# A change to a kernel

A Trainium2 kernel in Tile for eight cores. Each change is traced through the code before it is run; then its result is given, and at the end why.

## The inputs

From the reference program:

~~~python
kernel_name = 'mk_xattn_ffn_d1_seqx_r8_4cc2b4'
~~~

The reference program's inputs, by name, type and shape, before any split over the cores:

~~~text
x: bfloat16 [64, 128, 128]
ctx_1024: bfloat16 [64, 77, 128]
L0_xattn_W_ih: bfloat16 [512, 256]
L0_xattn_W_hh: bfloat16 [512, 128]
L0_xattn_b_ih: bfloat16 [512]
L0_xattn_b_hh: bfloat16 [512]
L0_xattn_Wq: bfloat16 [128, 128]
L0_xattn_Wout: bfloat16 [128, 256]
L0_xattn_b_out: bfloat16 [128]
L0_ffn_gate_w: bfloat16 [8, 128]
L0_ffn_gate_b: bfloat16 [8]
L0_ffn_expert_w: bfloat16 [8, 128, 128]
L0_ffn_expert_b: bfloat16 [8, 128]
~~~

## The kernel

This version passes the check below. Parts that the changes do not touch are left out, as marked.

~~~python
from concourse import bass, mybir
from concourse.libnrt import PhysicalAddress, get_dma_mask_from_physical, ultra_logical_to_physical_nc
from concourse.masks import make_identity
BF = mybir.dt.bfloat16
F32 = mybir.dt.float32
I32 = mybir.dt.int32
U32 = mybir.dt.uint32
AF = mybir.ActivationFunctionType
OP = mybir.AluOpType
AX = mybir.AxisListType
ET = mybir.EngineType
NCORE = 8
B = 8
T = 128
D = 128
S = 77
NE = 8
NS = 2
NB = B // NS
NK = 4
HT = T // 2
IBLK = 42
RB = 7
GIDX = (1, 0, 2, 3)
SCORE_LIMIT = 64.0
PERIOD = 2622
LAG = 296
FILL = (2250, 2022)
OFF = dict(PA=0, AF=200, AI=281, DA=406, DS=606, A2=823, DH=1014, DM=988, PK=1263, PW=1371,
           AE=1542, PZ=1797, DR=1949, DSC=2166, A4=2367)
def input_shard_spec():
    r = ("core_a", "core_b", "hbm")
    return {"x": (r, None, None), "ctx_1024": (r, None, None)}
def kernel(tc, ins, outs):
# ... lines 35 to 42 left out
    with tc.sbuf_pool(name="const", bufs=1) as cp:
        x_tok = cp.tile([128, NK, 2, D], BF, name="x_tok")
        ctx_tok = cp.tile([S, B, D], BF, name="ctx_tok")
        wih_n = cp.tile([128, 4, 256], BF, name="wih_n")
        whh_n = cp.tile([128, 4, 128], BF, name="whh_n")
        wq_n = cp.tile([128, 128], BF, name="wq_n")
        wout_n = cp.tile([128, 256], BF, name="wout_n")
        brow = cp.tile([128, 4, 128], BF, name="brow")
        bo_bc = cp.tile([S, 128], BF, name="bo_bc")
        ew_n = cp.tile([128, NE, 128], BF, name="ew_n")
        ebT = cp.tile([128, NE], BF, name="ebT")
        ew_z = cp.tile([128, NE, 128], BF, name="ew_z")
        gw_n = cp.tile([NE, 128], BF, name="gw_n")
        gb_bc = cp.tile([B, NE], BF, name="gb_bc")
        warm = cp.tile([128, 1], F32, name="warm")
# ... lines 58 to 64 left out
        order.__enter__()
        nc.gpsimd.memset(brow[:], 0.0)
        nc.sync.dma_start(out=wq_n[:], in_=wq[:, :])
        nc.sync.dma_start(out=wout_n[:], in_=wout[:, :])
        nc.sync.dma_start(out=brow[0:1, :, :], in_=bih.rearrange("(o g n) -> o g n", o=1, g=4))
        nc.sync.dma_start(out=brow[1:2, :, :], in_=bhh.rearrange("(o g n) -> o g n", o=1, g=4))
        nc.sync.dma_start(out=whh_n[:], in_=whh.rearrange("(g p) k -> p g k", p=128))
        nc.sync.dma_start(out=bo_bc[:], in_=bout.rearrange("(o n) -> o n", o=1).to_broadcast((S, 128)))
        nc.sync.dma_start(out=ew_n[:], in_=ew.rearrange("e o d -> o e d"))
        nc.sync.dma_start(out=gw_n[:], in_=gw[:, :])
        nc.sync.dma_start(out=gb_bc[:], in_=gb.rearrange("(o n) -> o n", o=1).to_broadcast((B, NE)))
        nc.sync.dma_start(out=ebT[:], in_=eb.rearrange("e o -> o e"))
        busy = cp.tile([128, 512], BF, name="busy")
# ... lines 78 to 80 left out
        ident = cp.tile([128, 128], BF, name="ident")
        make_identity(nc, ident[:])
        ones_w = cp.tile([128, IBLK * NB], BF, name="ones_w")
        nc.vector.memset(ones_w[:], 0.0)
        nc.vector.memset(ones_w[0:2, :], 1.0)
        ones = cp.tile([128, 128], BF, name="ones")
        nc.vector.memset(ones[:], 1.0)
        KT = cp.tile([128, B, 128], BF, name="KT")
        nc.gpsimd.memset(KT[:, :, S:], 0.0)
        V = cp.tile([128, B, 128], BF, name="V")
        nc.gpsimd.memset(V[64:128], 0.0)
        zones = cp.tile([128, 128], BF, name="zones")
        nc.vector.memset(zones[:], 0.0)
        nc.vector.memset(zones[:S, :], 1.0)
        half = cp.tile([128, B], F32, name="half")
        nc.vector.memset(half[:], -0.5)
        TT = [cp.tile([128, 12 * NB + 8], F32, name=f"TT{s}") for s in range(NS)]
        RZ = [cp.tile([128, NB, 2], F32, name=f"RZ{s}") for s in range(NS)]
        d1 = [TT[s][:, 0:4 * NB] for s in range(NS)]
        d0 = [TT[s][:, 4 * NB:8 * NB] for s in range(NS)]
        for s in range(NS):
            nc.gpsimd.memset(TT[s][:], 0.0)
            nc.gpsimd.memset(RZ[s][:], 0.0)
            v1 = d1[s].rearrange("p (j q) -> p j q", q=4)
            v0 = d0[s].rearrange("p (j q) -> p j q", q=4)
            nc.gpsimd.memset(v1[:, :, 1], 1.0)
            nc.gpsimd.memset(v0[:, :, 1], 1.0)
            nc.gpsimd.memset(v0[:, :, 3], 0.5)
        xT = cp.tile([128, B, T], BF, name="xT")
        wx = cp.tile([128, 4, 128], BF, name="wx")
        wa = cp.tile([128, 4, 128], BF, name="wa")
        wh = cp.tile([128, 4, 128], BF, name="wh")
        woc = cp.tile([128, 128], BF, name="woc")
        woh = cp.tile([128, 128], BF, name="woh")
        ctxT = cp.tile([128, B, S], BF, name="ctxT")
        ewT = cp.tile([128, NE, 128], BF, name="ewT")
        gwT = cp.tile([128, NE], F32, name="gwT")
        attnT = cp.tile([128, NK, 2, 2, HT], BF, name="attnT")
        unsafe = cp.tile([1, 1], I32, name="unsafe")
        def ln_stats(src, tag, mid=None):
            st = cp.tile([128, B, 6], F32, name="st" + tag)
            mv = cp.tile([128, B, 2], F32, name="mv" + tag)
            ve = cp.tile([128, B], F32, name="ve" + tag)
            rs = cp.tile([128, B], F32, name="rs" + tag)
            for q in range(2):
# ... lines 126 to 131 left out
                nc.vector.tensor_scalar_add(ve[:, cs], mv[:, cs, 1], 1e-5)
                nc.gpsimd.tensor_tensor(out=rs[:, cs], in0=ve[:, cs], in1=half[:, cs], op=OP.pow)
                if mid and q == 0:
                    mid()
# ... lines 136 to 139 left out
        if True:
            GF = [gpool.tile([128, T, NB], F32, name=f"GF{s}") for s in range(NS)]
            GB = [gpool.tile([128, 512], F32, name=f"GI{s}") for s in range(NS)]
            GI = [GB[s][:, 0:IBLK * 3 * NB].rearrange("p (c k b) -> p c k b", k=3, b=NB) for s in range(NS)]
            xp = [GF[s][:].rearrange("p t b -> p (t b)").rearrange("p (j d) -> p j d", d=D) for s in range(NS)]
            def mm(o, l, r, start=False):
                return nc.tensor.matmul(o, l, r, start=start, stop=True, skip_group_check=True)
            def xs(s, t0, n):
                return xT[:, s * NB:(s + 1) * NB, t0:t0 + n].rearrange("p b t -> p t b")
            def refill(s, g, q):
                k = q % 3
                t0 = g * RB
                c0 = t0 % IBLK
                n = min(RB, T - t0)
                dst = GI[s][:, c0:c0 + n, k, :]
                if q < 3:
                    mm(dst, wx[:, GIDX[1 + k], :], xs(s, t0, n), start=(g + q == 0))
                else:
                    mm(dst, brow[:, GIDX[1 + k], :], ones_w[:, 0:n * NB])
            def fill_f(s, q, part):
                dst = GF[s][:, 32 * q:32 * q + 32, :]
                if part == 0:
                    mm(dst, wx[:, 1, :], xs(s, 32 * q, 32), start=(q == 0))
                else:
                    mm(dst, brow[:, 1, :], ones_w[:, 0:128])
            with tc.psum_pool(name="pp", bufs=1) as pp:
                pd = pp.tile([128, 512], F32, name="tx")
                for _ in range(9):
                    nc.tensor.matmul(pd[:], busy[:, 0:128], busy[:])
                xh = cp.tile([128, B, D], BF, name="xh")
                mv1, rs1 = ln_stats(lambda j: x3[:, j, :], "a", lambda: nc.vector.tensor_scalar_mul(wih_n[:, 2, :], wih_n[:, 2, :], 2.0))
                pw_ = pp.tile([128, 8, 128], BF, name="tw")
# ... lines 172 to 176 left out
                for h in range(2):
                    p = pp.tile([128, 4, 128], BF, name=f"tc{h}")
                    for i in range(4):
                        nc.tensor.transpose(p[:, i, :S], ctx_tok[:, 4 * h + i, :], ident[:S, :S])
                    pc.append(p)
                nc.scalar.copy(ctxT[:, 0:4, :], pc[0][:, :, :S])
                nc.scalar.copy(wx[:], pw_[:, 0:4, :])
                nc.scalar.copy(ctxT[:, 4:8, :], pc[1][:, :, :S])
                nc.scalar.mul(brow[0:2, 2, :], brow[0:2, 2, :], 2.0)
                def norm_x(s):
                    for j in range(4 * s, 4 * s + 4):
                        nc.vector.tensor_scalar(out=xh[:, j, :], in0=x3[:, j, :], scalar1=mv1[:, j, 0:1],
                                                scalar2=rs1[:, j:j + 1], op0=OP.subtract, op1=OP.mult)
                def norm_t(s):
                    p = pp.tile([128, 4, 128], BF, name="tx")
                    for i in range(4):
                        nc.tensor.transpose(p[:, i, :], xh[:, 4 * s + i, :], ident[:])
                    nc.scalar.copy(xT[:, 4 * s:4 * s + 4, :].rearrange("p (k h) (t w) -> p k w h t", h=2, w=2),
                                   p[:].rearrange("p (k w) (h t) -> p k w h t", k=2, h=2))
                def fill(s):
                    fill_f(s, 0, 0)
                    fill_f(s, 0, 1)
                    for g in range(2):
                        for q in range(6):
                            refill(s, g, q)
                def kmat(h):
                    pk = pp.tile([128, 4, S], F32, name=f"tc{h}")
                    nc.tensor.matmul(pk[:], wq_n[:], ctxT[:, 4 * h:4 * h + 4, :])
                    nc.scalar.mul(KT[:, 4 * h:4 * h + 4, :S], pk[:], 0.5)
                def vmat(h):
                    pv = pp.tile([S, 4, 128], F32, name=f"tc{h}")
                    for i in range(4):
                        nc.tensor.matmul(pv[:, i, :], ctxT[:, 4 * h + i, :], woc[:], start=(i == 0), stop=True, skip_group_check=True)
                    nc.vector.tensor_tensor(out=V[:S, 4 * h:4 * h + 4, :], in0=pv[:], in1=bo_bc[:].unsqueeze(1).to_broadcast((S, 4, 128)), op=OP.add)
                def warmer(n, name):
                    for _ in range(n):
                        nc.tensor.matmul(pp.tile([128, 512], F32, name=name)[:], busy[:, 0:128], busy[:])
# ... lines 214 to 221 left out
                p = pp.tile([128, 8, 128], BF, name="tw")
                for g in range(4):
                    nc.tensor.transpose(p[:, g, :], whh_n[:, g, :], ident[:])
                for g in range(4):
                    nc.tensor.transpose(p[:, 4 + g, :], wih_n[:, g, 128:256], ident[:])
                nc.scalar.mul(wh[:], p[:, 0:4, :], 0.5)
                vmat(0)
                fill(0)
                norm_t(1)
                vmat(1)
                nc.scalar.copy(wa[:], p[:, 4:8, :])
                fill(1)
                rr = cp.tile([128, B, 2, 2], BF, name="rr")
                rm = cp.tile([128, B, 2, 2], BF, name="rm")
                ones8 = cp.tile([B, 128], F32, name="ones8")
                id8 = cp.tile([B, B], F32, name="id8")
                xb = cp.tile([128, B, D], BF, name="xb")
                x2T = cp.tile([128, B, 2, 128], BF, name="x2T")
                nc.gpsimd.memset(rr[:], 0.0)
                nc.gpsimd.memset(rm[:], 0.0)
                nc.gpsimd.memset(ones8[:], 1.0)
                nc.gpsimd.tensor_copy(id8[:], ident[:B, :B])
                nc.gpsimd.memset(x2T[:], 0.0)
                nc.gpsimd.memset(xb[:], 1.0)
                kneg = cp.tile([128, B, S], BF, name="kneg")
                kabs = cp.tile([128, B, S], BF, name="kabs")
                nc.gpsimd.tensor_scalar(out=kneg[:], in0=KT[:, :, :S], scalar1=-1.0, scalar2=0.0, op0=OP.mult, op1=OP.max)
                nc.gpsimd.tensor_scalar(out=kabs[:], in0=KT[:, :, :S], scalar1=0.0, scalar2=None, op0=OP.max)
                nc.gpsimd.tensor_add(kabs[:], kabs[:], kneg[:])
                ksum = cp.tile([1, B, S], F32, name="ksum")
                kmax = cp.tile([1, 1], F32, name="kmax")
                nc.gpsimd.tensor_reduce(out=ksum[:], in_=kabs[:], axis=AX.C, op=OP.add)
                nc.gpsimd.tensor_reduce(out=kmax[:], in_=ksum[:], axis=AX.XYZWC, op=OP.max)
                nc.gpsimd.tensor_scalar(out=unsafe[:], in0=kmax[:], scalar1=SCORE_LIMIT / 2, scalar2=None, op0=OP.is_gt)
                nc.gpsimd.tensor_tensor(out=ew_z[:], in0=ew_n[:], in1=ew_n[:, :, 0:1].to_broadcast((128, NE, 128)), op=OP.subtract)
                nc.gpsimd.tensor_copy(ew_z[:, :, 0:1], ebT[:].unsqueeze(2))
                order.__exit__(None, None, None)
            with tc.psum_pool(name="sp", bufs=1) as sp:
                P = 4 * NB + 2
                TF = [cp.tile([128, NB], F32, name=f"TF{s}") for s in range(NS)]
                H = [cp.tile([128, NB], BF, name=f"H{s}") for s in range(NS)]
                EX = [cp.tile([128, NB], BF, name=f"E{s}") for s in range(NS)]
                SB = [sp.tile([128, 8, NB], F32, name=f"SB{s}") for s in range(NS)]
                UX = [sp.tile([128, 64], F32, name=f"UB{s}") for s in range(NS)]
                UB = [UX[s][:, 0:4 * NB].rearrange("p (a b) -> p a b", a=4) for s in range(NS)]
                igo = [TT[s][:, 0:3 * P].rearrange("p (g w) -> p g w", g=3)[:, :, 0:4 * NB].rearrange("p g (j q) -> p g j q", q=4)[:, :, :, 0] for s in range(NS)]
                to = [TT[s][:, 2 * P:2 * P + 4 * NB].rearrange("p (j q) -> p j q", q=4)[:, :, 0] for s in range(NS)]
                aslot = [d1[s].rearrange("p (j q) -> p j q", q=4)[:, :, 2] for s in range(NS)]
                cflat = [SB[s][:, 4:8, :].rearrange("p a b -> p (a b)") for s in range(NS)]
                cst = [cflat[s].rearrange("p (j q) -> p j q", q=4)[:, :, 3] for s in range(NS)]
                ug = [UB[s][:, 0:2, :].rearrange("p a b -> p (a b)") for s in range(NS)]
                uv = [ug[s].rearrange("p (j q) -> p j q", q=2) for s in range(NS)]
                yf = [UB[s][:, 2:4, :].rearrange("p a b -> p (a b)") for s in range(NS)]
                yv = [yf[s].rearrange("p (k h q) -> p k h q", q=2, h=2)[:, :, :, 1] for s in range(NS)]
                semA = [tc.alloc_semaphore(f"semA{s}") for s in range(NS)]
                semD = [tc.alloc_semaphore(f"semD{s}") for s in range(NS)]
                semP = [tc.alloc_semaphore(f"semP{s}") for s in range(NS)]
                semC = [tc.alloc_semaphore(f"semC{s}") for s in range(NS)]
                semY = [tc.alloc_semaphore(f"semY{s}") for s in range(NS)]
                cnt = {}
                def inc(ins, sem, key):
                    ins.then_inc(sem, 1)
                    cnt[id(sem)] = cnt.get(id(sem), 0) + 1
                    cnt[key] = cnt[id(sem)]
                def wt(ins, sem, key):
                    return ins.wait_op(sem, cnt[key], "sem-ge")
                def at(j):
                    return attnT[:, j // 2, j % 2, :, :].rearrange("p h t -> p (h t)")
                st2 = cp.tile([128, B, 6], F32, name="st2")
                mv2 = cp.tile([128, B, 2], F32, name="mv2")
                ve2 = cp.tile([128, B], F32, name="ve2")
                rs2 = cp.tile([128, B], F32, name="rs2")
                def stats2(q):
                    js = range(4 * q, 4 * q + 4)
                    ops = [nc.vector.bn_stats(out=st2[:, j, :], in_=xp[j // 4][:, j % 4, :]) for j in js]
                    ops += [nc.vector.bn_aggr(out=mv2[:, j, :], in_=st2[:, j, :]) for j in js]
                    ops.append(nc.vector.tensor_scalar_add(ve2[:, 4 * q:4 * q + 4], mv2[:, 4 * q:4 * q + 4, 1], 1e-5))
                    return ops
                def gi(s, t):
                    return GI[s][:, t % IBLK, :, :]
                def two(ap):
                    return ap.rearrange("p (k h) -> p k h", h=2)
                def stage(name, s, t):
                    h = H[s]
                    A, Dv, Pe = semA[s], semD[s], semP[s]
                    key = (name, s, t)
                    if name == "PA":
                        if t:
                            i3 = gi(s, t)
                            a = attnT[:, 2 * s:2 * s + 2, (t - 1) % 2, :, (t - 1) // 2]
                            i = mm(two(GF[s][:, t, :]), wa[:, 1, :], a)
                            wt(i, A, ("A4", s, t - 1))
                            inc(i, Pe, ("PAF", s, t))
                            for k in range(3):
                                i = mm(two(i3[:, k, :]), wa[:, GIDX[1 + k], :], a)
                            inc(i, Pe, key)
                    elif name == "AF":
                        i = nc.scalar.activation(TF[s][:], GF[s][:, t, :], AF.Tanh, scale=0.5)
                        if t:
                            wt(i, Pe, ("PAF", s, t))
                        inc(i, A, key)
                    elif name == "AI":
                        i = nc.scalar.activation(igo[s], gi(s, t), AF.Tanh, scale=0.5)
                        if t:
                            wt(i, Pe, ("PA", s, t))
                        inc(i, semC[s], key)
                    elif name == "DA":
                        if t:
                            i = nc.vector.scalar_tensor_tensor(out=aslot[s], in0=TF[s][:], scalar=1.0, in1=cst[s], op0=OP.add, op1=OP.mult)
                            wt(i, A, ("AF", s, t))
                        else:
                            i = nc.vector.memset(aslot[s], 0.0)
                        inc(i, semC[s], key)
                    elif name == "DS":
                        i = nc.vector.tensor_tensor_scan(out=cflat[s], data0=d0[s], data1=d1[s], initial=0.0, op0=OP.mult, op1=OP.add)
                        i.wait_op(semC[s], 2 * (t + 1), "sem-ge")
                        inc(i, Dv, key)
                    elif name == "DM":
                        if t + IBLK < T:
                            nc.vector.memset(gi(s, t), 0.0)
                    elif name == "A2":
                        i = nc.scalar.activation(SB[s][:, 2, :], cst[s], AF.Tanh)
                        wt(i, Dv, ("DS", s, t))
                        inc(i, A, key)
                    elif name == "DH":
                        i = nc.vector.scalar_tensor_tensor(out=h[:], in0=to[s], scalar=1.0, in1=SB[s][:, 2, :], op0=OP.add, op1=OP.mult)
                        wt(i, A, ("A2", s, t))
                        inc(i, Dv, key)
                    elif name == "PK":
                        for j in range(NB):
                            i = mm(SB[s][:, 0, j:j + 1], KT[:, s * NB + j, :], h[:, j:j + 1], start=(j == 0))
                            if j == 0:
                                wt(i, Dv, ("DH", s, t))
                        inc(i, Pe, key)
                    elif name == "PW":
                        mm(uv[s][:, :, 1], woh[:], h[:], start=True)
                        if t + 1 < T:
                            i3 = gi(s, t + 1)
                            mm(GF[s][:, t + 1, :], wh[:, 1, :], h[:])
                            for k in range(3):
                                mm(i3[:, k, :], wh[:, GIDX[1 + k], :], h[:])
                    elif name == "AE":
                        i = nc.scalar.activation(EX[s][:], SB[s][:, 0, :], AF.Exp)
                        wt(i, Pe, ("PK", s, t))
                        inc(i, A, key)
                    elif name == "PZ":
                        i = mm(SB[s][:, 1, :], zones[:], EX[s][:])
                        wt(i, A, ("AE", s, t))
                        inc(i, Pe, ("PZZ", s, t))
                        for j in range(NB):
                            i = mm(uv[s][:, j, 0:1], V[:, s * NB + j, :], EX[s][:, j:j + 1])
                        inc(i, semY[s], key)
                    elif name == "DR":
                        i = nc.vector.reciprocal(out=RZ[s][:, :, 1], in_=SB[s][:, 1, :])
                        wt(i, Pe, ("PZZ", s, t))
                        inc(i, semY[s], key)
                    elif name == "DSC":
                        i = nc.vector.tensor_tensor_scan(out=yf[s], data0=RZ[s][:].rearrange("p a b -> p (a b)"), data1=ug[s],
                                                         initial=0.0, op0=OP.mult, op1=OP.add)
                        i.wait_op(semY[s], 2 * (t + 1), "sem-ge")
                        inc(i, Dv, key)
                    elif name == "A4":
                        i = nc.scalar.activation(attnT[:, 2 * s:2 * s + 2, t % 2, :, t // 2], yv[s], AF.Tanh)
                        wt(i, Dv, ("DSC", s, t))
                        inc(i, A, key)
                ev = []
                for t in range(T):
                    for s in range(NS):
                        for k, o in OFF.items():
                            ev.append((t * PERIOD + s * (LAG - 190 if k == "DM" else LAG) + o, k, s, t))
                for s in range(NS):
                    early = [("FI", (s, g), q) for g in range(2, IBLK // RB) for q in range(6)]
                    early += [("FF", (s, q), part) for q in range(1, 4) for part in range(2)]
                    for n, e in enumerate(early):
                        ev.append(((1 + n) * PERIOD + s * LAG + FILL[s],) + e)
                    for g in range(IBLK // RB, (T + RB - 1) // RB):
                        for q in range(6):
                            ev.append(((g * RB - IBLK + RB + 2 + q) * PERIOD + s * LAG + FILL[s], "FI", (s, g), q))
                last = (T - 1) * PERIOD
                ev.append((last + 1950, "X0", 0, 0))
                ev.append((last + 2700, "XA", 0, 0))
                ev.append((last + LAG + 1950, "X0", 1, 0))
                ev.sort(key=lambda e: e[0])
                done = {}
                every_tile = []
                with tc.tile_critical(name="recurrence", done=done):
                    for _, k, a_, b_ in ev:
                        if k == "FI":
                            refill(a_[0], a_[1], b_)
                        elif k == "FF":
                            fill_f(a_[0], a_[1], b_)
                        elif k == "X0":
                            inc(mm(xp[a_], ident[:], x_tok[:, 2 * a_:2 * a_ + 2, :, :], start=True), semP[1], ("X0", a_))
                        elif k == "XA":
                            for j in range(4):
                                i = mm(xp[0][:, j, :], at(j), ident[:])
                                if j == 0:
                                    wt(i, semA[0], ("A4", 0, T - 1))
                            inc(i, semP[1], ("XA", 0))
                        else:
                            stage(k, a_, b_)
                    for s in range(NS):
                        every_tile += [attnT, TT[s], TF[s], EX[s], SB[s], UX[s], GF[s], H[s], RZ[s], GB[s]]
                    done[(semP[1], cnt[id(semP[1])])] = [GF[0], GF[1], x_tok, ident]
                    every_tile += [KT, zones, wa, xT, wx, brow, ones_w, wh, woh, V]
                    done[(semA[1], cnt[id(semA[1])])] = every_tile
        redo = nc.values_load(unsafe[0:1, 0:1], min_val=0, max_val=1)
        with tc.If(redo > 0):
            with tc.psum_pool(name="rp", bufs=1) as rp:
                hs = cp.tile([128, B], BF, name="hs")
                ats = cp.tile([128, B], BF, name="ats")
                cs = cp.tile([128, B], F32, name="cs")
                identf = cp.tile([128, 128], F32, name="identf")
# ... lines 435 to 438 left out
                tg = cp.tile([128, 4, B], F32, name="tg")
                p1 = cp.tile([128, B], F32, name="p1")
                p2 = cp.tile([128, B], F32, name="p2")
                tcs = cp.tile([128, B], F32, name="tcs")
                scs = cp.tile([128, B], F32, name="scs")
                nm = cp.tile([B, 1], F32, name="nm")
                exs = cp.tile([B, S], F32, name="exs")
                zs = cp.tile([B, 1], F32, name="zs")
                rzs = cp.tile([B, 1], F32, name="rzs")
                als = cp.tile([B, 128], BF, name="als")
                alT = cp.tile([128, B], BF, name="alT")
                nc.vector.memset(als[:], 0.0)
                with tc.For_i(0, HT) as t2:
                    for w in range(2):
                        xt = cp.tile([128, B, 1], BF, name="xts")
                        nc.vector.tensor_copy(xt[:], xT[:].rearrange("p b (t w) -> p b t w", w=2)[:, :, bass.ds(t2, 1), w])
                        gp = rp.tile([128, 4, B], F32, name="rgp")
                        for k in range(4):
                            o = gp[:, k, :]
                            nc.tensor.matmul(o, wx[:, k, :], xt[:, :, 0], start=(k == 0), stop=False, skip_group_check=True)
                            nc.tensor.matmul(o, brow[:, k, :], ones_w[:, 0:B], start=False, stop=False, skip_group_check=True)
                            nc.tensor.matmul(o, wh[:, k, :], hs[:], start=False, stop=False, skip_group_check=True)
                            nc.tensor.matmul(o, wa[:, k, :], ats[:], start=False, stop=True, skip_group_check=True)
                        nc.scalar.activation(tg[:], gp[:], AF.Tanh, scale=0.5)
                        nc.vector.scalar_tensor_tensor(out=p1[:], in0=tg[:, 1, :], scalar=1.0, in1=cs[:], op0=OP.add, op1=OP.mult)
                        nc.vector.scalar_tensor_tensor(out=p2[:], in0=tg[:, 0, :], scalar=1.0, in1=tg[:, 2, :], op0=OP.add, op1=OP.mult)
                        nc.vector.tensor_add(p1[:], p1[:], p2[:])
                        nc.vector.tensor_scalar_mul(cs[:], p1[:], 0.5)
                        nc.scalar.activation(tcs[:], cs[:], AF.Tanh)
                        nc.vector.scalar_tensor_tensor(out=hs[:], in0=tg[:, 3, :], scalar=1.0, in1=tcs[:], op0=OP.add, op1=OP.mult)
                        sy = rp.tile([128, 2, B], F32, name="scp")
                        scp = sy[:, 0, :]
# ... lines 471 to 473 left out
                        sct = rp.tile([B, 128], F32, name="sct")
# ... lines 475 to 478 left out
                        nc.vector.reduce_sum(out=zs[:], in_=exs[:], axis=AX.X)
                        nc.vector.reciprocal(out=rzs[:], in_=zs[:])
                        nc.vector.tensor_scalar_mul(als[:, 0:S], exs[:], rzs[:, 0:1])
                        alp = rp.tile([128, B], BF, name="alp")
# ... lines 483 to 486 left out
                        for b in range(B):
                            nc.tensor.matmul(yps[:, b:b + 1], V[:, b, :], alT[:, b:b + 1], start=False, stop=True, skip_group_check=True)
                        nc.scalar.activation(ats[:], yps, AF.Tanh)
                        nc.scalar.copy(attnT[:, :, w, :, bass.ds(t2, 1)], ats[:].rearrange("p (k h o) -> p k h o", h=2, o=1))
                mm(xp[0], ident[:], x_tok[:, 0:2, :, :], start=True)
                for j in range(4):
                    mm(xp[0][:, j, :], at(j), ident[:])
        with tc.psum_pool(name="fp", bufs=1) as fp:
            atok = cp.tile([128, B, D], BF, name="atok")
            nc.scalar.activation(warm[:], attnT[:, 3, 1, 1, HT - 1:HT], AF.Gelu)
            def xj(j):
                return xp[j // 4][:, j % 4, :]
            tail = tc.manual_schedule(engines={ET.DVE, ET.PE, ET.Activation})
            tail.__enter__()
            stats2(0)
            nc.gpsimd.tensor_tensor(out=rs2[:, 0:4], in0=ve2[:, 0:4], in1=half[:, 0:4], op=OP.pow)
            for j in range(4, B):
                mm(xj(j), at(j), ident[:])
            stats2(1)
            nc.gpsimd.tensor_tensor(out=rs2[:, 4:8], in0=ve2[:, 4:8], in1=half[:, 4:8], op=OP.pow)
            for q in range(2):
                p = fp.tile([128, 5, 128], BF, name=f"ft{q}")
# ... lines 509 to 515 left out
            te = fp.tile([128, 8, 128], BF, name="ft2")
# ... lines 517 to 519 left out
            def warmer(n):
                p = fp.tile([128, 512], F32, name="ft0")
                for _ in range(n):
                    nc.tensor.matmul(p[:], busy[:, 0:128], busy[:])
            warmer(5)
            nmr = cp.tile([128, B], F32, name="nmr")
            rh = cp.tile([128, B], BF, name="rh")
            nh = cp.tile([128, B], BF, name="nh")
            nc.vector.scalar_tensor_tensor(out=nmr[:], in0=mv2[:, :, 0], scalar=-1.0, in1=rs2[:], op0=OP.mult, op1=OP.mult)
            nc.vector.tensor_copy(rh[:], rs2[:])
            nc.gpsimd.tensor_copy(nh[:], nmr[:])
            for h in range(2):
                pr = slice(64 * h, 64 * h + 64)
                nc.vector.tensor_copy(rr[pr, :, h, 0], rh[pr, :])
                nc.vector.tensor_sub(rr[pr, :, h, 1], rs2[pr, :], rh[pr, :])
                nc.gpsimd.tensor_copy(rm[pr, :, h, 0], nh[pr, :])
                nc.gpsimd.tensor_sub(rm[pr, :, h, 1], nmr[pr, :], nh[pr, :])
            gl = fp.tile([128, 256], F32, name="gl")
            pl = gl[:, 0:16].rearrange("p (k h q) -> p k h q", k=NK, h=2)
# ... lines 539 to 543 left out
            xps = [fp.tile([128, 4, 128], BF, name=f"ft{1 + q}") for q in range(2)]
            def norm2(j):
                if 4 <= j < 7:
                    nc.vector.tensor_scalar(out=xb[:, j, 1:], in0=xj(j)[:, 1:], scalar1=rs2[:, j:j + 1], scalar2=nmr[:, j:j + 1],
                                            op0=OP.mult, op1=OP.add)
                else:
                    nc.scalar.activation(xb[:, j, 1:], xj(j)[:, 1:], AF.Identity, bias=nmr[:, j:j + 1], scale=rs2[:, j:j + 1])
            def turn2(j):
                nc.tensor.transpose(xps[j // 4][:, j % 4, :], xb[:, j, :], ident[:])
            def take2(q):
                for h in range(2):
                    nc.scalar.copy(x2T[:, 4 * q:4 * q + 4, h, 64 * h:64 * h + 64], xps[q][:, :, 64 * h:64 * h + 64])
# ... lines 556 to 559 left out
            pooled = cp.tile([128, B], F32, name="pooled")
# ... lines 561 to 568 left out
            lg = cp.tile([B, NE], F32, name="lg")
            nc.vector.tensor_tensor(out=lg[:], in0=lp, in1=gb_bc[:], op=OP.add)
            top = cp.tile([B, 8], F32, name="top")
            idx = cp.tile([B, 8], U32, name="idx")
            rt = cp.tile([B, 4], F32, name="rt")
            rx = cp.tile([B, B, 4], F32, name="rx")
            sel = cp.tile([1, B, 2], I32, name="sel")
            tied = cp.tile([1, 1], I32, name="tied")
            thd = cp.tile([128, NK], F32, name="thd")
            gt = cp.tile([128, NK, 2], F32, name="gt")
# ... lines 579 to 582 left out
            nc.vector.tensor_copy(rt[:, 0:2], idx[:, 0:2])
            def spread(dst, v, n):
                nc.vector.tensor_tensor(out=dst, in0=id8[:].unsqueeze(2).to_broadcast((B, B, n)),
                                        in1=v.unsqueeze(1).to_broadcast((B, B, n)), op=OP.mult)
            spread(rx[:], rt[:], 4)
            rp_ = gl[:, 64:64 + 4 * B].rearrange("p (b q) -> p b q", q=4)
# ... lines 589 to 598 left out
            fin = cp.tile([128, NK, 2, D], BF, name="fin")
            every = [cp.tile([128, NCORE, 2 * D], BF, name=f"every{k}") for k in range(NK)]
# ... lines 601 to 603 left out
            def experts(k):
                yp = GB[k % 2][:].rearrange("p (w i d) -> p w i d", w=2, i=2)
                for h in range(2):
                    for i in range(2):
                        w_ = ewT[:, bass.ds(picks[(2 * k + h) * 2 + i], 1), :]
                        for w in range(2):
                            nc.tensor.matmul(yp[:, w, i, :], x2T[:, 2 * k + w, h, :], w_, start=(w + h + i == 0), stop=(h == 1), skip_group_check=True)
                yps[k] = yp
# ... lines 612 to 615 left out
            with tc.If(t0 > 0):
                gex = cp.tile([B, NE], F32, name="gex")
                gat = cp.tile([B, NE], F32, name="gat")
                gsum = cp.tile([B, 1], F32, name="gsum")
                gsx = cp.tile([B, B, NE], F32, name="gsx")
                gab = cp.tile([128, NK, NE], F32, name="gab")
# ... lines 622 to 638 left out
                for j in range(B):
                    for e0 in (0, 4):
                        yd = fp.tile([128, 4, 128], F32, name="ft0")
                        nc.tensor.matmul(yd[:], x2T[:, j, 0, :], ewT[:, e0:e0 + 4, :], start=True, stop=False)
                        nc.tensor.matmul(yd[:], x2T[:, j, 1, :], ewT[:, e0:e0 + 4, :], start=False, stop=True)
                        yg = cp.tile([128, 4, 128], F32, name="ygd")
# ... lines 645 to 648 left out
            for k in range(NK):
# ... lines 650 to 655 left out
                yg = cp.tile([128, 2, 2, 128], F32, name=f"yg{k}")
                yu = cp.tile([128, 2, 128], F32, name=f"yu{k}")
# ... lines 658 to 686 left out
~~~

## The check

Each version is built for the chip and then run in the instruction-level simulator with its race detector on. The run must end, and the outputs must be finite and agree with the reference within bounds. A version can fail by a data race, a semaphore race, a deadlock, NaN or inf, wrong values, a read of memory that it has not written, or a refusal by the build. The simulator fills memory that was never written with NaN and refuses most reads of bytes that still belong to an earlier tile. Tile gives a tile its slot at its first write; tiles of one tag take their slots in the order in which the code first writes them, while other ready work may be reordered; a deadlock over slots is found when the kernel is built.

## Change 1, to the kernel above

~~~diff
--- before.py
+++ after.py
@@ -21,13 +21,17 @@
 HT = T // 2
 IBLK = 42
 RB = 7
-GIDX = (1, 0, 2, 3)
+GIDX = (3, 0, 2, 1)
+TINY = 2.0 ** -100
+TINY_BITS = 27 << 23
+SIGN_BIT = -2147483648
 SCORE_LIMIT = 64.0
-PERIOD = 2622
+PERIOD = 2491
 LAG = 296
-FILL = (2250, 2022)
-OFF = dict(PA=0, AF=200, AI=281, DA=406, DS=606, A2=823, DH=1014, DM=988, PK=1263, PW=1371,
-           AE=1542, PZ=1797, DR=1949, DSC=2166, A4=2367)
+FILL = (2119, 1891)
+OFF = dict(PA=0, AG=254, AO=315, DS=467, A2=692, DH=883, PK=1132, PW=1240,
+           AE=1411, PZ=1666, DR=1818, DSC=2035, A4=2236,
+           DB=(960, 1035), DM=(1105, 1130), DC=(1256, 1335), DI=(1460, 1546))
 def input_shard_spec():
     r = ("core_a", "core_b", "hbm")
     return {"x": (r, None, None), "ctx_1024": (r, None, None)}
@@ -94,18 +98,14 @@
         nc.vector.memset(zones[:S, :], 1.0)
         half = cp.tile([128, B], F32, name="half")
         nc.vector.memset(half[:], -0.5)
-        TT = [cp.tile([128, 12 * NB + 8], F32, name=f"TT{s}") for s in range(NS)]
+        TT = [cp.tile([128, NB, 10], F32, name=f"TT{s}") for s in range(NS)]
         RZ = [cp.tile([128, NB, 2], F32, name=f"RZ{s}") for s in range(NS)]
-        d1 = [TT[s][:, 0:4 * NB] for s in range(NS)]
-        d0 = [TT[s][:, 4 * NB:8 * NB] for s in range(NS)]
         for s in range(NS):
             nc.gpsimd.memset(TT[s][:], 0.0)
             nc.gpsimd.memset(RZ[s][:], 0.0)
-            v1 = d1[s].rearrange("p (j q) -> p j q", q=4)
-            v0 = d0[s].rearrange("p (j q) -> p j q", q=4)
-            nc.gpsimd.memset(v1[:, :, 1], 1.0)
-            nc.gpsimd.memset(v0[:, :, 1], 1.0)
-            nc.gpsimd.memset(v0[:, :, 3], 0.5)
+            nc.gpsimd.memset(TT[s][:, :, 2:4], 1.0)
+            nc.gpsimd.memset(TT[s][:, :, 6], 1.0 / TINY)
+            nc.gpsimd.memset(TT[s][:, :, 8:10], TINY)
         xT = cp.tile([128, B, T], BF, name="xT")
         wx = cp.tile([128, 4, 128], BF, name="wx")
         wa = cp.tile([128, 4, 128], BF, name="wa")
@@ -159,9 +159,9 @@
             def fill_f(s, q, part):
                 dst = GF[s][:, 32 * q:32 * q + 32, :]
                 if part == 0:
-                    mm(dst, wx[:, 1, :], xs(s, 32 * q, 32), start=(q == 0))
+                    mm(dst, wx[:, GIDX[0], :], xs(s, 32 * q, 32), start=(q == 0))
                 else:
-                    mm(dst, brow[:, 1, :], ones_w[:, 0:128])
+                    mm(dst, brow[:, GIDX[0], :], ones_w[:, 0:128])
             with tc.psum_pool(name="pp", bufs=1) as pp:
                 pd = pp.tile([128, 512], F32, name="tx")
                 for _ in range(9):
@@ -257,18 +257,17 @@
                 nc.gpsimd.tensor_copy(ew_z[:, :, 0:1], ebT[:].unsqueeze(2))
                 order.__exit__(None, None, None)
             with tc.psum_pool(name="sp", bufs=1) as sp:
-                P = 4 * NB + 2
                 TF = [cp.tile([128, NB], F32, name=f"TF{s}") for s in range(NS)]
                 H = [cp.tile([128, NB], BF, name=f"H{s}") for s in range(NS)]
                 EX = [cp.tile([128, NB], BF, name=f"E{s}") for s in range(NS)]
-                SB = [sp.tile([128, 8, NB], F32, name=f"SB{s}") for s in range(NS)]
+                CB = [cp.tile([128, NB], I32, name=f"CB{s}") for s in range(NS)]
+                SB = [sp.tile([128, 9, NB], F32, name=f"SB{s}") for s in range(NS)]
                 UX = [sp.tile([128, 64], F32, name=f"UB{s}") for s in range(NS)]
                 UB = [UX[s][:, 0:4 * NB].rearrange("p (a b) -> p a b", a=4) for s in range(NS)]
-                igo = [TT[s][:, 0:3 * P].rearrange("p (g w) -> p g w", g=3)[:, :, 0:4 * NB].rearrange("p g (j q) -> p g j q", q=4)[:, :, :, 0] for s in range(NS)]
-                to = [TT[s][:, 2 * P:2 * P + 4 * NB].rearrange("p (j q) -> p j q", q=4)[:, :, 0] for s in range(NS)]
-                aslot = [d1[s].rearrange("p (j q) -> p j q", q=4)[:, :, 2] for s in range(NS)]
-                cflat = [SB[s][:, 4:8, :].rearrange("p a b -> p (a b)") for s in range(NS)]
-                cst = [cflat[s].rearrange("p (j q) -> p j q", q=4)[:, :, 3] for s in range(NS)]
+                blk = [TT[s][:].rearrange("p j c -> p (j c)").rearrange("p (m w) -> p m w", w=2) for s in range(NS)]
+                igf = [TT[s][:, :, 1:10].rearrange("p j (k w) -> p k j w", w=3)[:, :, :, 0] for s in range(NS)]
+                cflat = [SB[s][:, 4:9, :].rearrange("p a b -> p (a b)") for s in range(NS)]
+                cst = [cflat[s].rearrange("p (j q) -> p j q", q=5)[:, :, 4] for s in range(NS)]
                 ug = [UB[s][:, 0:2, :].rearrange("p a b -> p (a b)") for s in range(NS)]
                 uv = [ug[s].rearrange("p (j q) -> p j q", q=2) for s in range(NS)]
                 yf = [UB[s][:, 2:4, :].rearrange("p a b -> p (a b)") for s in range(NS)]
@@ -276,6 +275,7 @@
                 semA = [tc.alloc_semaphore(f"semA{s}") for s in range(NS)]
                 semD = [tc.alloc_semaphore(f"semD{s}") for s in range(NS)]
                 semP = [tc.alloc_semaphore(f"semP{s}") for s in range(NS)]
+                semE = [tc.alloc_semaphore(f"semE{s}") for s in range(NS)]
                 semC = [tc.alloc_semaphore(f"semC{s}") for s in range(NS)]
                 semY = [tc.alloc_semaphore(f"semY{s}") for s in range(NS)]
                 cnt = {}
@@ -309,42 +309,54 @@
                         if t:
                             i3 = gi(s, t)
                             a = attnT[:, 2 * s:2 * s + 2, (t - 1) % 2, :, (t - 1) // 2]
-                            i = mm(two(GF[s][:, t, :]), wa[:, 1, :], a)
-                            wt(i, A, ("A4", s, t - 1))
-                            inc(i, Pe, ("PAF", s, t))
                             for k in range(3):
                                 i = mm(two(i3[:, k, :]), wa[:, GIDX[1 + k], :], a)
+                                if k == 0:
+                                    wt(i, A, ("A4", s, t - 1))
                             inc(i, Pe, key)
-                    elif name == "AF":
-                        i = nc.scalar.activation(TF[s][:], GF[s][:, t, :], AF.Tanh, scale=0.5)
-                        if t:
-                            wt(i, Pe, ("PAF", s, t))
-                        inc(i, A, key)
-                    elif name == "AI":
-                        i = nc.scalar.activation(igo[s], gi(s, t), AF.Tanh, scale=0.5)
+                            i = mm(two(GF[s][:, t, :]), wa[:, GIDX[0], :], a)
+                            inc(i, Pe, ("PAO", s, t))
+                    elif name == "AG":
+                        i = nc.scalar.activation(igf[s], gi(s, t), AF.Tanh, scale=0.5)
                         if t:
                             wt(i, Pe, ("PA", s, t))
                         inc(i, semC[s], key)
-                    elif name == "DA":
+                    elif name == "AO":
+                        i = nc.scalar.activation(TF[s][:], GF[s][:, t, :], AF.Tanh, scale=0.5)
                         if t:
-                            i = nc.vector.scalar_tensor_tensor(out=aslot[s], in0=TF[s][:], scalar=1.0, in1=cst[s], op0=OP.add, op1=OP.mult)
-                            wt(i, A, ("AF", s, t))
-                        else:
-                            i = nc.vector.memset(aslot[s], 0.0)
-                        inc(i, semC[s], key)
+                            wt(i, Pe, ("PAO", s, t))
+                        inc(i, A, key)
                     elif name == "DS":
-                        i = nc.vector.tensor_tensor_scan(out=cflat[s], data0=d0[s], data1=d1[s], initial=0.0, op0=OP.mult, op1=OP.add)
-                        i.wait_op(semC[s], 2 * (t + 1), "sem-ge")
+                        i = nc.vector.tensor_tensor_scan(out=cflat[s], data0=blk[s][:, :, 0], data1=blk[s][:, :, 1],
+                                                         initial=0.0, op0=OP.mult, op1=OP.add)
+                        i.wait_op(semC[s], 2 * t + 1, "sem-ge")
                         inc(i, Dv, key)
+                    elif name == "DB":
+                        if t + 1 < T:
+                            i = nc.vector.tensor_scalar(out=CB[s][:], in0=cst[s].bitcast(I32), scalar1=SIGN_BIT, scalar2=TINY_BITS,
+                                                        op0=OP.bitwise_and, op1=OP.bitwise_or)
+                            wt(i, Dv, ("DS", s, t))
+                            inc(i, semE[s], key)
+                    elif name == "DC":
+                        if t + 1 < T:
+                            i = nc.vector.scalar_tensor_tensor(out=TT[s][:, :, 8:10], in0=cst[s].unsqueeze(2).to_broadcast((128, NB, 2)), scalar=0.5,
+                                                               in1=CB[s][:].bitcast(F32).unsqueeze(2).to_broadcast((128, NB, 2)), op0=OP.mult, op1=OP.add)
+                            wt(i, semE[s], ("DB", s, t))
+                            inc(i, semE[s], key)
+                    elif name == "DI":
+                        if t + 1 < T:
+                            i = nc.vector.reciprocal(out=TT[s][:, :, 6], in_=TT[s][:, :, 8])
+                            wt(i, semE[s], ("DC", s, t))
+                            inc(i, semC[s], key)
                     elif name == "DM":
                         if t + IBLK < T:
                             nc.vector.memset(gi(s, t), 0.0)
                     elif name == "A2":
-                        i = nc.scalar.activation(SB[s][:, 2, :], cst[s], AF.Tanh)
+                        i = nc.scalar.activation(SB[s][:, 2, :], cst[s], AF.Tanh, scale=0.5)
                         wt(i, Dv, ("DS", s, t))
                         inc(i, A, key)
                     elif name == "DH":
-                        i = nc.vector.scalar_tensor_tensor(out=h[:], in0=to[s], scalar=1.0, in1=SB[s][:, 2, :], op0=OP.add, op1=OP.mult)
+                        i = nc.vector.scalar_tensor_tensor(out=h[:], in0=TF[s][:], scalar=1.0, in1=SB[s][:, 2, :], op0=OP.add, op1=OP.mult)
                         wt(i, A, ("A2", s, t))
                         inc(i, Dv, key)
                     elif name == "PK":
@@ -357,7 +369,7 @@
                         mm(uv[s][:, :, 1], woh[:], h[:], start=True)
                         if t + 1 < T:
                             i3 = gi(s, t + 1)
-                            mm(GF[s][:, t + 1, :], wh[:, 1, :], h[:])
+                            mm(GF[s][:, t + 1, :], wh[:, GIDX[0], :], h[:])
                             for k in range(3):
                                 mm(i3[:, k, :], wh[:, GIDX[1 + k], :], h[:])
                     elif name == "AE":
@@ -388,7 +400,7 @@
                 for t in range(T):
                     for s in range(NS):
                         for k, o in OFF.items():
-                            ev.append((t * PERIOD + s * (LAG - 190 if k == "DM" else LAG) + o, k, s, t))
+                            ev.append((t * PERIOD + (o[s] if isinstance(o, tuple) else s * LAG + o), k, s, t))
                 for s in range(NS):
                     early = [("FI", (s, g), q) for g in range(2, IBLK // RB) for q in range(6)]
                     early += [("FF", (s, q), part) for q in range(1, 4) for part in range(2)]
@@ -398,9 +410,9 @@
                         for q in range(6):
                             ev.append(((g * RB - IBLK + RB + 2 + q) * PERIOD + s * LAG + FILL[s], "FI", (s, g), q))
                 last = (T - 1) * PERIOD
-                ev.append((last + 1950, "X0", 0, 0))
-                ev.append((last + 2700, "XA", 0, 0))
-                ev.append((last + LAG + 1950, "X0", 1, 0))
+                ev.append((last + 1819, "X0", 0, 0))
+                ev.append((last + 2570, "XA", 0, 0))
+                ev.append((last + LAG + 1819, "X0", 1, 0))
                 ev.sort(key=lambda e: e[0])
                 done = {}
                 every_tile = []
@@ -421,7 +433,7 @@
                         else:
                             stage(k, a_, b_)
                     for s in range(NS):
-                        every_tile += [attnT, TT[s], TF[s], EX[s], SB[s], UX[s], GF[s], H[s], RZ[s], GB[s]]
+                        every_tile += [attnT, TT[s], TF[s], CB[s], EX[s], SB[s], UX[s], GF[s], H[s], RZ[s], GB[s]]
                     done[(semP[1], cnt[id(semP[1])])] = [GF[0], GF[1], x_tok, ident]
                     every_tile += [KT, zones, wa, xT, wx, brow, ones_w, wh, woh, V]
                     done[(semA[1], cnt[id(semA[1])])] = every_tile
~~~

### Trace

1. The diff, hunk by hunk.
 - Constants: `GIDX` is now (3, 0, 2, 1). `PERIOD`, `FILL` and `OFF` change, and DB, DM, DC and DI get absolute per-stream times.
 - `TT` becomes [128, 4, 10] with new constant memsets.
 - `fill_f` uses `GIDX[0]`.
 - Views: `CB` (int32, SBUF) is new, `SB` grows to [128, 9, 4] fp32 = 144 bytes, `blk`, `igf`, `cflat` and `cst` are rebuilt, and `semE` is added.
 - Stages: PA, AF and AI become PA, AG and AO. DA is removed. DB, DC and DI are added. A2 gets a scale, and DH reads `TF`.
 - PW's gate index, the event loop, the X0/XA times and `every_tile` follow.

2. Does the new scan compute the same cell? `blk` pairs columns, so data0 is columns 0, 2, 4, 6, 8 and data1 is 1, 3, 5, 7, 9 of each j. `igf` takes 1:10 as three groups of three and so writes columns 1, 4, 7: gates `GIDX[1..3]` = 0, 2, 1, that is i, g, f. The scan steps give ti, then ti+1, then tg(1+ti), then tg(1+ti)/x + tf, then tg(1+ti) + x·tf + x. Column 0 is 0, so each j restarts. The state is 2c with x = c, and DC supplies 0.5·`cst`. A2 then uses `scale=0.5`. The values match.

3. Can x be zero, or 1/x overflow? `TINY_BITS` = 27<<23 is 2^-100. DB keeps the sign of `cst` and ORs this in, so both terms of DC have one sign and |x| is at least 2^-100. At t = 0, column 6 is 2^100 and columns 8 and 9 are 2^-100. The product stays below about 2^102, so no inf arises.

4. Shapes and operands. `cflat` is 5·4 = 20 elements and `blk[:, :, 0]` is 20. DC has one PSUM input (`cst`) and one SBUF input (`CB`). DB reads 4-byte PSUM words and writes int32 SBUF; in raw-bit mode, the Trainium skill says, an immediate is a raw pattern. `SB` at 144 bytes stays inside one bank. `CB` is written by DB before DC reads it. Nothing here is refused by a printed rule.

5. `semC` counts. AG adds one per t, and DI one per t below T-1. DS at t waits for 2t+1: at t=0 it is 1 (AG), at t=1 it is 3 (two AG, one DI), at t=127 it is 255 = 128 + 127. Could AG(t+1) fill in for DI(t-1)? AG(t+1) waits PA(t+1), which waits A4(t), which descends from DS(t), so it cannot. `semE` is raised only by DVE: DC waits 2t+1 and DI waits 2t+2. These counts are sound.

6. Byte hazards in `TT`. DC(t) rewrites columns 8 and 9 after DB waited for DS(t); DI follows DC; DS(t+1) waits for DI. AG(t+1) writes columns 1, 4, 7 only after A4(t). `TF` is written by AO before A2 on the same ACT queue, and DH waits A2. The bytes are ordered.

7. PSUM banks need their own check. The Trainium skill's PSUM page states that two different engines on one bank and quadrant at once collide even at disjoint columns, and must be guarded by bank. Which accesses to `SB[s]` are new? DB and DC both read `cst` there on DVE.

8. Stream 0: DVE order is DH at 883, DB at 960, DC at 1256. PK(0), on PE at 1132, runs `mm(SB[s][:, 0, j:j + 1], ...)` and waits only for `("DH", s, t)`. DB waits for DS through `semD`, and DC for DB through `semE`. Does anything order PK(0,t) against DB(0,t) or DC(0,t)? PK's wait is satisfied once DH finishes, and DB and DC come after DH in the queue. Neither DVE wait names `semP`. So a PE write to the `SB[0]` bank and DVE reads of it run with no order between them, from t = 0. The bytes differ (row 0 against rows 5 to 8) but the bank is one.

9. Stream 1: DB is at 1035 while DH is at 883+296 = 1179, so DB(1) now precedes DH(1). A2(1), on ACT at 988, reads `cst` and writes `SB[1][:, 2, :]`, waiting only for DS(1). DB(1) also waits only for DS(1). So ACT and DVE share the `SB[1]` bank unordered. DC(1) at 1335 and PK(1) at 1428 both follow DH(1) and are unordered too.

10. What of the moved DM? Formerly DM(0) at 988 stood before DH(0) at 1014 on DVE, so PK's wait for DH also covered PW's writes into `GB[0]`. Now DM(0) is at 1105, after DH(0) at 883. PW(0,t) writes row t+1 of `GB[0]` on PE after a wait for DH(0,t) only, while `nc.vector.memset(gi(s, t), 0.0)` writes row t of the same bank. At t=0 these are rows 0 and 1, with no order; the same holds up to t = 85. DM(1) at 1130 still precedes DH(1) at 1179, so stream 1 stays closed here.

11. Could Tile add the missing order? All of this lies inside `tc.tile_critical`, where synchronization is hand-written, and the waits are exactly those printed. Event offsets fix only the issue order on each queue; they are not waits.

12. Remaining places. X0 at last+1819 overwrites `GF[0]` after AO(0, T-1), through PK's wait for DH. The redo block indexes `wx[:, k, :]` directly, so `GIDX` does not touch it. `CB` is in the release list. `ln_stats` is partly left out, but this change does not touch it.

13. Weighing. Arithmetic, shapes, semaphore counts and byte order hold. Three bank pairs lost or never had an order: PK against DB/DC on `SB`, A2 against DB(1) on `SB[1]`, and PW against DM(0) on `GB[0]`. The first to be met are in step t = 0, and the offsets place them close together in time. The forecast is a race report for a PSUM bank conflict. The doubt is whether the detector counts disjoint bytes in one bank.

Verdict before the run: it fails with a data race (chance of passing: 15 in 100).

### Result

The version failed with a data race.

~~~text
concourse.bass_interp.WorkerRaceCondition: Worker process crashed during simulation: 1 (exit code 1), 2 (exit code 1), 3 (exit code 1), 4 (exit code 1), 5 (exit code 1), 6 (exit code 1), 7 (exit code 1), 8 (exit code 1)
Worker 1 raised bass_rust.PsumBankConflict: PSUM bank conflict (core 0): DVE READ(SB0_360) and the earlier PE WRITE(SB0_360) both use PSUM bank 4, partitions 0-31, and nothing orders them: the earlier instruction is PE instruction #156 and engine DVE is only synchronized with PE instructions through #154. Two engines may not access one 2048-byte PSUM bank within the same 32-partition quadrant at the same time, reads included and whether or not their bytes overlap (here partitions 0-127 on PE and 0-127 on DVE): the bank is one single-ported RAM per partition and the hardware does not arbitrate. [cut]
Prior Instruction I-384 :  PE Matmult out=[dt.float32@SB0_360_set+1:[[36, 128], [1, 1]]] in=[dt.bfloat16@H0_354_set+1:[[4, 128], [1, 1]], dt.bfloat16@KT_142_set+128:[[1024, 128], [1, 128]]] start_tensor_calc=False stop_tensor_calc=True tile_size=(128, 128) tile_position=(0, 0)  layer=timed_kernel
Current Instruction I-378 : DVE TensorScalarPtr wait:S[semD0]>=1 out=[dt.int32@CB0_358_set:[[4, 128], [1, 4]]] in=[dt.int32@SB0_360_set+20:[[36, 128], [5, 4]], -2147483648, 226492416] op0=AluOpType.bitwise_and reverse0=False op1=AluOpType.bitwise_or reverse1=False apply_transpose=False is_tensor_scalar_addr=False is_scalar_tensor_tensor=False is_tensor_tensor_scan=False negate_second_output=False  update:S[semE0]++1 layer=timed_kernel
Prior Instruction Traceback:
File "kernel.py", line 434, in kernel
stage(k, a_, b_)
~~~

## Trying a fix

Step 8 found it: I-378, waiting `semD0`>=1, is DB(0,0), and I-384 is a PK(0,0) matmul, both in the `SB0` bank. Steps 9 and 10 name the sibling pairs. DB and DC belong after DR; DM(0) belongs between DS(0) and DH(0).

~~~diff
--- before.py
+++ after.py
@@ -32,5 +32,5 @@
 OFF = dict(PA=0, AG=254, AO=315, DS=467, A2=692, DH=883, PK=1132, PW=1240,
            AE=1411, PZ=1666, DR=1818, DSC=2035, A4=2236,
-           DB=(960, 1035), DM=(1105, 1130), DC=(1256, 1335), DI=(1460, 1546))
+           DB=(2410, 2440), DM=(857, 1130), DC=(2640, 2680), DI=(2840, 2880))
 def input_shard_spec():
     r = ("core_a", "core_b", "hbm")
~~~

DR waits for PZZ, which descends from AE, PK and A2, so DB and DC follow every other engine's access to `SB`; the next ones descend from DS(t+1), queued behind DI at 2880. DM(0) follows AG through DS and precedes PW through DH. Counts on `semC` and `semE` stay valid. The remaining risk is a fault in the never-reached numerics or later steps. Chance of passing: 85 in 100.

The patched version passed the check.

The pass bears out one line of `OFF` as a cure of all the bank pairs together; no pair was tested alone, and nothing was run on a chip. It adds no wait: DR's existing wait and DVE's queue order DB and DC. They give up their issue slots beside PK, AE and PZ, and DI now comes shortly before the next DS. By the same reading, placing DB and DC between A2 and DH, with DB waiting for A2, would also do; that was not run.

## Why change 1 failed

The rule comes from the Trainium skill's PSUM page and from the message: two engines may not access one bank and quadrant at once, even at disjoint bytes.

In the earlier kernel, DA and DS stood before DH in DVE's strict FIFO, so PK's wait covered them; DR waited for PZZ. A chip would be harmed when the two overlap: the skill says a collision raises `PSUM_COLLISION` and colliding readers mostly get wrong data.

The trace in hindsight. The forecast was right, and step 8 decided it. Step 13's count of three pairs is short: AE on ACT also reads the `SB[s]` bank and waits only for PK, so it too is unordered with DC, and in stream 0 with DB. The first matmul of PZ, which writes `SB[s][:, 1, :]` on PE and waits only for AE, is unordered with DC too. The result settles the doubt in step 13: the detector does count disjoint bytes in one bank. The second fault, DM(0) against PW on `GB[0]` in step 10, was not the one reported (not run apart). The patched version lacks it: `DM=(857, 1130)` puts both memsets before DH at 883 and 1179. The pairs in step 9 are gone there as well, since DB and DC follow DR.

To carry over. When a change adds or moves an access to a PSUM bank, read or write, check that waits and queue order together order it against every other engine's accesses to that bank and quadrant, whichever bytes they touch. An instruction placed after the one whose completion releases another engine is not covered by that release.
